# A change to a kernel

A Trainium2 kernel in Tile for eight cores. Each change is traced through the code before it is run; then its result is given, and at the end why.

## The inputs

From the reference program:

~~~python
kernel_name = 'mk_sandwich_d1_jaxref_r4_64e541'
~~~

The reference program's inputs, by name, type and shape, before any split over the cores:

~~~text
L0_attn_x: bfloat16 [2, 2048, 256]
L0_attn_Wq: bfloat16 [256, 256]
L0_attn_Wk: bfloat16 [256, 256]
L0_attn_Wv: bfloat16 [256, 256]
L0_attn_Wo: bfloat16 [256, 256]
L0_attn_q_norm_w: bfloat16 [16]
L0_attn_k_norm_w: bfloat16 [16]
L0_ffn_w1_w: bfloat16 [1024, 256]
L0_ffn_w1_s: bfloat16 [1024]
L0_ffn_w2_w: bfloat16 [1024, 256]
L0_ffn_w2_s: bfloat16 [1024]
L0_ffn_h1_w: bfloat16 [1024, 1024]
L0_ffn_h1_s: bfloat16 [1024]
L0_ffn_h2_w: bfloat16 [1024, 1024]
L0_ffn_h2_s: bfloat16 [1024]
L0_ffn_w3_w: bfloat16 [256, 1024]
L0_ffn_w3_s: bfloat16 [256]
~~~

## The kernel

This version passes the check below.

~~~python
import contextlib
import functools
import numpy as np
import ml_dtypes
import concourse.bass as bass
import concourse.tile as tile
from concourse import mybir
from concourse.libnrt import (
    TRN2_NUM_CORES_PER_NODE,
    PhysicalAddress,
    get_dma_mask_from_physical,
    logical_to_physical_core_id,
)
from concourse.kernels.custom_comms.subchip_allgather import CoreProgram, Write, plan as quad_plan
ACT = mybir.ActivationFunctionType
ALU = mybir.AluOpType
F32 = mybir.dt.float32
BF16 = mybir.dt.bfloat16
T, D, H, HD = 2048, 256, 16, 16
NCH = 4
WCUT = (1536, 1280)
HID = 1024
ALL8 = ("core_a", "core_b", "hbm")
GROUPS = [list(range(8))]
def input_shard_spec():
    return {
        "L0_attn_x": ("core_a", None, None),
        "L0_ffn_w1_w": (ALL8, None),
        "L0_ffn_w1_s": (ALL8,),
        "L0_ffn_w2_w": (ALL8, None),
        "L0_ffn_w2_s": (ALL8,),
        "L0_ffn_h1_w": (ALL8, None),
        "L0_ffn_h1_s": (ALL8,),
        "L0_ffn_h2_w": (ALL8, None),
        "L0_ffn_h2_s": (ALL8,),
        "L0_ffn_w3_w": (None, ALL8),
    }
@functools.cache
def chip_plan():
    node = TRN2_NUM_CORES_PER_NODE
    phys = [logical_to_physical_core_id(lg, 0, trn_type="TRN2") for lg in range(node)]
    progs = {}
    for lg, ps in enumerate(phys):
        first = lg - lg % 8
        masks = [(pd, get_dma_mask_from_physical(ps, pd)) for pd in phys[first : first + 8]]
        taken, writes = 0, {}
        for pd, mask in sorted(masks, key=lambda m: bin(m[1]).count("1")):
            mine = [e for e in range(16) if (mask & ~taken) >> e & 1][:2]
            assert len(mine) == 2
            engines = sum(1 << e for e in mine)
            taken |= engines
            writes[pd] = Write(pd, engines)
        progs[ps] = CoreProgram(ps, lg % 8, tuple(writes[pd] for pd, _ in masks))
    return tuple(progs[ph] for ph in range(node))
def _tables():
    inv = 1.0 / 10000.0 ** (np.arange(0, HD, 2, dtype=np.float32) / HD)
    fr = np.outer(np.arange(T, dtype=np.float32), inv).astype(np.float32)
    c, s = np.cos(fr), np.sin(fr)
    cos = np.concatenate([c, c], 1)
    sin = np.concatenate([-s, s], 1)
    cs = np.stack([cos, sin], 1)
    cs = cs.reshape(4, 4, 4, 32, 2, HD).transpose(2, 1, 3, 0, 4, 5)
    cs = cs.reshape(4, 128, NCH * 2 * HD)
    key = np.arange(128)[None, None, :]
    q = np.arange(32)[None, :, None] + 32 * np.arange(4)[:, None, None]
    m = np.where(key > q, -30000.0, 0.0)
    m = np.tile(m[:, None], (1, 4, 1, 1)).reshape(4, 128, 128)
    ident = np.eye(128)
    rep = np.tile(np.eye(32)[None, :, None, :], (4, 1, 4, 1)).reshape(128, 128)
    per_core = np.concatenate([cs, m], 2)
    rows = np.stack([cos, sin], 1).reshape(16, 128, 2 * HD).transpose(1, 0, 2).reshape(128, 512)
    return (
        per_core.astype(np.float32).astype(ml_dtypes.bfloat16),
        np.concatenate([ident, rep], 1).astype(ml_dtypes.bfloat16),
        rows.astype(np.float32).astype(ml_dtypes.bfloat16),
    )
def kernel(tc, ins, outs):
    nc = tc.nc
    x = ins["L0_attn_x"]
    out = outs[0]
    pc_np, id_np, rt_np = _tables()
    pc_dram = nc.inline_tensor(pc_np, name="per_core_tables")
    id_dram = nc.inline_tensor(id_np, name="ident_tables")
    rt_dram = nc.inline_tensor(rt_np, name="row_tables")
    ET = mybir.EngineType
    I32 = mybir.dt.int32
    pid = nc.sync.partition_id()
    r = nc.sync.snap(pid % 4)
    with tc.sbuf_pool(name="const", bufs=1) as const, tc.sbuf_pool(name="work", bufs=2) as work:
        nc.scalar.preload_act_table_set("natural_log_exp_and_others")
        nw = const.tile([128, 2, HD], BF16, name="nw")
        for n, w in enumerate(("q", "k")):
            nc.gpsimd.dma_start(
                out=nw[:, n, :], in_=ins[f"L0_attn_{w}_norm_w"][:].partition_broadcast(128)
            )
        xt = const.tile([128, NCH, D], BF16, name="xt")
        xv = x[0, :, :].rearrange("(j i r t) d -> r j i t d", j=4, i=4, r=4, t=32)
        tabs = const.tile([128, 128 + 128], BF16, name="tabs")
        idt = const.tile([128, 256], BF16, name="idt")
        nc.scalar.dma_start(out=idt[:], in_=id_dram[:, :])
        wqkv = const.tile([128, 2, 768], BF16, name="wqkv")
        for n, w in enumerate(("Wq", "Wk", "Wv")):
            nc.scalar.dma_start(
                out=wqkv[:, :, n * 256 : (n + 1) * 256],
                in_=ins["L0_attn_" + w][:, :].rearrange("(k p) o -> p k o", p=128),
            )
        for j in range(NCH):
            nc.sync.dma_start(
                out=xt[:, j, :],
                in_=xv[bass.ds(r, 1), j].rearrange("a i t d -> (a i) t d"),
            )
            if j == 0:
                nc.sync.dma_start(
                    out=tabs[:], in_=pc_dram[bass.ds(r, 1), :, :].rearrange("a p f -> (a p) f")
                )
        wo = const.tile([128, 2, 256], BF16, name="wo")
        wn = const.tile([128, 2816], BF16, name="wn")
        sc = const.tile([128, 6], BF16, name="sc")
        nc.sync.dma_start(out=wn[:, 0:256], in_=ins["L0_ffn_w1_w"][:, :])
        nc.sync.dma_start(out=wn[:, 256:512], in_=ins["L0_ffn_w2_w"][:, :])
        nc.sync.dma_start(out=wn[:, 512:1536], in_=ins["L0_ffn_h1_w"][:, :])
        nc.sync.dma_start(out=wn[:, 1536:2560], in_=ins["L0_ffn_h2_w"][:, :])
        nc.sync.dma_start(
            out=wn[:, 2560:2816].rearrange("p (k o) -> p k o", k=2),
            in_=ins["L0_ffn_w3_w"][:, :].rearrange("(k p) o -> p k o", p=128),
        )
        nc.sync.dma_start(out=wo[:], in_=ins["L0_attn_Wo"][:, :].rearrange("(k p) o -> p k o", p=128))
        for n, s in enumerate(("w1", "w2", "h1", "h2")):
            nc.gpsimd.dma_start(out=sc[:, n : n + 1], in_=ins[f"L0_ffn_{s}_s"][:].unsqueeze(1))
        nc.gpsimd.dma_start(out=sc[:, 4:6], in_=ins["L0_ffn_w3_s"][:].rearrange("(k p) -> p k", p=128))
        ident = idt[:, 0:128]
        irep = idt[:, 128:256].rearrange("p (g t) -> p g t", g=4)
        cs = tabs[:, 0:128].rearrange("p (j c d) -> p j c d", j=4, c=2)
        mk = tabs[:, 128:256]
        kr = [const.tile([128, 4, 4, 128], BF16, name=f"kr{j}") for j in range(NCH)]
        kt = [const.tile([128, 4, 4, 4, 32], BF16, name=f"kt{j}") for j in range(NCH)]
        vt = [const.tile([128, 4, H * 17], BF16, name=f"vt{j}") for j in range(NCH)]
        qt = const.tile([128, NCH, 4, 128], BF16, name="qt")
        snd = [const.tile([128, 512 + H * 17], BF16, name=f"snd{j}") for j in range(NCH)]
        qk = [const.tile([128, 2, H, 32], BF16, name=f"qk{j}") for j in range(NCH)]
        rope = const.tile([128, NCH, 2, 2, HD], BF16, name="rope")
        nws = const.tile([128, 2, HD], BF16, name="nws")
        wall = [const.tile([128, 8, n], BF16, name=f"wall{k}") for k, n in enumerate(WCUT)]
        wsnd = [const.tile([128, n], BF16, name=f"wsnd{k}") for k, n in enumerate(WCUT)]
        negm = const.tile([128, NCH, H], BF16, name="negm")
        x1 = const.tile([128, NCH, D], F32, name="x1")
        ao = const.tile([128, NCH, D], BF16, name="ao")
        yo = const.tile([128, NCH, D], BF16, name="yo")
        eps6 = const.tile([128, 1], F32, name="eps6")
        eps5 = const.tile([128, 1], F32, name="eps5")
        nc.vector.memset(eps6[:], 1e-6)
        nc.vector.memset(eps5[:], 1e-5)
        nc.vector.memset(negm[:], 0.0)
        for j in range(NCH):
            nc.vector.memset(kr[j][:], 0.0)
        for j in range(NCH):
            nc.gpsimd.memset(qk[j][:, :, :, 16:32], 0.0)
            nc.gpsimd.memset(qk[j][:, 1, :, 16:17], 1.0)
            nc.gpsimd.memset(snd[j][:, 512:].rearrange("p (h e) -> p h e", e=17)[:, :, 16:17], 1.0)
        flag = const.tile([128, 1], I32, name="flag")
        def norm_weights():
            nw2 = work.tile([128, 2, HD], F32, name="nw2")
            nmx = work.tile([128, 2], F32, name="nmx")
            nc.vector.tensor_mul(nw2[:], nw[:], nw[:])
            nc.vector.tensor_reduce(nmx[:], nw2[:], mybir.AxisListType.X, ALU.max)
            nc.vector.tensor_scalar(flag[:], nmx[:, 0:1], nmx[:, 1:2], 225.0, ALU.mult, ALU.is_gt)
            nc.vector.tensor_copy(nws[:, :, 0:8], nw[:, :, 8:16])
            nc.vector.tensor_copy(nws[:, :, 8:16], nw[:, :, 0:8])
            rope_tables(rope[:], cs, NCH)
        def rope_tables(dst, tab, rows):
            for c, w in enumerate((nw, nws)):
                nc.vector.tensor_mul(
                    dst[:, :, c],
                    tab[:, :, c, :].unsqueeze(2).to_broadcast([128, rows, 2, HD]),
                    w[:].unsqueeze(1).to_broadcast([128, rows, 2, HD]),
                )
        def rstd_of(dst, var, eps, scale=1.0):
            nc.scalar.activation(dst, var, ACT.Ln, bias=eps[:], scale=scale)
            nc.scalar.activation(dst, dst, ACT.Exp, scale=-0.5)
        def rstd_dve(var, n, scale, eps, tag):
            c = 0.703952253
            sv = 1.0 / (0.5 * c**3) ** 2
            v = work.tile([128, n], F32, name=f"v_{tag}")
            y = work.tile([128, n], F32, name=f"y_{tag}")
            a = work.tile([128, n], F32, name=f"a_{tag}")
            nc.vector.tensor_scalar(v[:], var, sv * scale, sv * eps, ALU.mult, ALU.add)
            nc.vector.tensor_scalar(
                y[:].bitcast(I32), v[:].bitcast(I32), -0.5, float(0x5F1FFFF9), ALU.mult, ALU.add
            )
            for k in (2.38924456, 3.0 / c**2):
                if n == 1:
                    nc.vector.scalar_tensor_tensor(a[:], y[:], v[:], y[:], ALU.mult, ALU.mult)
                else:
                    nc.vector.tensor_mul(a[:], y[:], y[:])
                    nc.vector.tensor_mul(a[:], a[:], v[:])
                nc.vector.scalar_tensor_tensor(y[:], a[:], k, y[:], ALU.subtract, ALU.mult)
            return y
        def ln(dst, src, tag, act=False):
            st = work.tile([128, 6], F32, name=f"st_{tag}")
            mv = work.tile([128, 2], F32, name=f"mv_{tag}")
            nc.vector.bn_stats(st[:], src)
            nc.vector.bn_aggr(mv[:], st[:])
            if act:
                y = work.tile([128, 1], F32, name=f"rs_{tag}")
                rstd_of(y[:], mv[:, 1:2], eps5)
            else:
                y = rstd_dve(mv[:, 1:2], 1, 1.0, 1e-5, tag)
            nc.vector.tensor_scalar(dst, src, mv[:, 0:1], y[:], ALU.subtract, ALU.mult)
        def head_rstd(uqk, act):
            u = uqk[:].rearrange("p n h d -> p (n h) d")
            sq = work.tile([128, 2 * H, HD], BF16, name="sq")
            if act:
                nc.scalar.activation(sq[:], u, ACT.Square)
            else:
                nc.vector.tensor_mul(sq[:], u, u)
            ss = work.tile([128, 2 * H], F32, name="ss")
            nc.vector.tensor_reduce(ss[:], sq[:], mybir.AxisListType.X, ALU.add)
            if act:
                rs = work.tile([128, 2 * H], F32, name="rsqk")
                rstd_of(rs[:], ss[:], eps6, scale=1.0 / HD)
            else:
                rs = rstd_dve(ss[:], 2 * H, 1.0 / HD, 1e-6, "qk")
            return rs
        def norm_rope(dst, uqk, rs, rp):
            u = uqk[:].rearrange("p n h d -> p (n h) d")
            un = work.tile([128, 2, H, HD], BF16, name="un")
            nc.vector.tensor_tensor(
                un[:].rearrange("p n h d -> p (n h) d"),
                u,
                rs[:].unsqueeze(2).to_broadcast([128, 2 * H, HD]),
                ALU.mult,
            )
            t1 = work.tile([128, 2, H, HD], BF16, name="t1")
            t2 = work.tile([128, 2, H, HD], BF16, name="t2")
            nc.vector.tensor_mul(t1[:], un[:], rp[:, 0].unsqueeze(2).to_broadcast([128, 2, H, HD]))
            for hf in range(2):
                o = slice(hf * 8, hf * 8 + 8)
                i = slice(8 - hf * 8, 16 - hf * 8)
                nc.vector.tensor_mul(
                    t2[:, :, :, o],
                    un[:, :, :, i],
                    rp[:, 1, :, o].unsqueeze(2).to_broadcast([128, 2, H, 8]),
                )
            nc.vector.tensor_add(dst[:, :, :, 0:16], t1[:], t2[:])
        def heads_transposed(tq, src):
            for g in range(4):
                nc.tensor.transpose(
                    tq[:, g, :], src[:, 4 * g : 4 * g + 4, :].rearrange("p h d -> p (h d)"), ident
                )
        qp = quad_plan(4, 0)
        xp = chip_plan()
        cc_kv, w_inc = {}, {}
        def to_dst(w, ap, sem):
            pa = PhysicalAddress.from_phys(w.dst)
            return bass.Dst(ap, rid=pa.rid, pnc=pa.pnc, write_sem=sem.sem)
        def send_kv(cc, chunks):
            for arm in tc.SwitchCoreId([ET.Pool], n=128):
                me = qp[arm.pa.phys]
                o = me.rank
                for n in chunks:
                    trs = []
                    for w in me.writes:
                        dst = lambda ap: to_dst(w, ap, cc.sems[n])
                        pieces = [
                            (
                                [snd[n][32 * hh : 32 * hh + 17, 0:512]],
                                [dst(kr[n][32 * hh : 32 * hh + 17, o, :, :].rearrange("p g t -> p (g t)"))],
                            )
                            for hh in range(4)
                        ]
                        for i in range(4):
                            pieces.append(
                                ([snd[n][32 * i : 32 * i + 32, 512:]], [dst(vt[n][32 * o : 32 * o + 32, i, :])])
                            )
                        trs.append(bass.RemoteDMATransfer(dma_engine_mask=w.engines, pieces=pieces))
                    cc.remote_dma_fused(trs)
        def send_w(cc, k):
            w_inc[k] = cc.remote_dma_broadcast_einops(
                wall[k][:], wsnd[k][:], remote_sem=cc.sems[NCH + k], repeat="R p f -> S p R f"
            )
        def wait_kv(cc, j):
            cc.wait_inc(cc.sems[j], 16, acquire=[kr[j][:], vt[j][:]])
            for g in range(4):
                nc.vector.tensor_copy(
                    kt[j][:, g].rearrange("p i o t -> p o i t"),
                    kr[j][:, :, g, :].rearrange("p o (i t) -> p o i t", i=4),
                )
        def wait_w(cc, k):
            cc.wait_inc(cc.sems[NCH + k], w_inc[k], acquire=[wall[k][:]])
        every = [const.tile([128, 2, 4, D], BF16, name=f"every{j}") for j in range(NCH)]
        outbound = contextlib.ExitStack()
        def open_out():
            cc_kv["out"] = outbound.enter_context(
                tc.collective(
                    replica_groups=GROUPS, shared_outs=[a[:] for a in every], sems=NCH, stream="out"
                )
            )
        def gather(j):
            cc = cc_kv["out"]
            for arm in tc.SwitchCoreId([ET.Pool], n=128):
                me = xp[arm.pa.phys]
                b, o = me.rank // 4, me.rank % 4
                trs = []
                for rank, w in enumerate(me.writes):
                    dst = lambda ap: to_dst(w, ap, cc.sems[j])
                    if rank == 0:
                        pieces = [
                            (
                                [yo[32 * i : 32 * i + 32, j, :]],
                                [dst(every[j][32 * o : 32 * o + 32, b, i, :])],
                            )
                            for i in range(4)
                        ]
                    else:
                        rows = slice(32 * o, 32 * o + 2)
                        pieces = [([yo[rows, j, 0:16]], [dst(every[j][rows, b, 0, 0:16])])]
                    trs.append(bass.RemoteDMATransfer(dma_engine_mask=w.engines, pieces=pieces))
                cc.remote_dma_fused(trs)
        def store(j):
            cc = cc_kv["out"]
            cc.wait_inc(cc.sems[j], 16, acquire=[every[j][:]])
            for b in range(2):
                (nc.scalar if b and j == 3 else nc.sync).dma_start(
                    out=out[b, :, :].rearrange("(j i p) d -> j p i d", j=4, i=4)[j], in_=every[j][:, b]
                )
        def load_flag():
            return nc.values_load(
                flag[0:1, 0:1],
                engines=[ET.SP, ET.PE, ET.Activation, ET.DVE],
                min_val=0,
                max_val=1,
            )
        def row_maxima(unsafe):
            mx = contextlib.ExitStack()
            mp = mx.enter_context(tc.sbuf_pool(name="mx", bufs=1))
            ka = mp.tile([128, 4, T], BF16, name="ka")
            qa = mp.tile([128, NCH, 4, 128], BF16, name="qa")
            with tc.If(unsafe > 0):
                rt = mp.tile([128, 16, 2, HD], BF16, name="rt")
                rr = mp.tile([128, 16, 2, 2, HD], BF16, name="rr")
                nc.sync.dma_start(out=rt[:].rearrange("p n c d -> p (n c d)"), in_=rt_dram[:, :])
                rope_tables(rr[:], rt[:], 16)
                buf = mp.tile([128, 2, H, 32], BF16, name="buf")
                nc.vector.memset(buf[:], 0.0)
                for n in range(0, 16 + NCH, 2):
                    c = 1 if n < 16 else 0
                    uqk = st([128, 2, H, HD], F32)
                    if n < 16:
                        xs = mp.tile([128, 2, D], BF16, name="xs")
                        nc.sync.dma_start(
                            out=xs[:], in_=x[0, 128 * n : 128 * n + 256, :].rearrange("(a p) d -> p a d", p=128)
                        )
                        src, rp = xs[:], rr[:, n : n + 2, :, 1]
                    else:
                        src, rp = xt[:, n - 16 : n - 14, :], rope[:, n - 16 : n - 14, :, 0]
                    for a in range(2):
                        xm = mp.tile([128, D], BF16, name="xm")
                        ln(xm[:], src[:, a], "x", True)
                        tp = ft([128, 2, 128], BF16)
                        for k in range(2):
                            nc.tensor.transpose(tp[:, k, :], xm[:, k * 128 : (k + 1) * 128], ident)
                        xmt = mp.tile([128, 2, 128], BF16, name="xmt")
                        nc.scalar.copy(xmt[:], tp[:])
                        for k in range(2):
                            nc.tensor.matmul(
                                uqk[:, a], xmt[:, k, :], wqkv[:, k, 256 * c : 256 * c + 256], start=k == 0, stop=k == 1
                            )
                    norm_rope(buf, uqk, head_rstd(uqk, True), rp.rearrange("p a c d -> p c a d"))
                    for a in range(2):
                        tq = st([128, 4, 128], BF16)
                        heads_transposed(tq, buf[:, a])
                        if n < 16:
                            nc.scalar.copy(ka[:, :, 128 * (n + a) : 128 * (n + a) + 128], tq[:])
                        else:
                            nc.scalar.copy(qa[:, n + a - 16], tq[:])
                cm = mp.tile([128, 4, 128], F32, name="cm")
                nc.vector.memset(cm[:], 0.0)
                for i in range(4):
                    rows = slice(32 * i, 32 * i + 32)
                    nc.vector.tensor_copy(cm[rows, i, :], mk[rows, :])
                    if i < 3:
                        nc.vector.memset(cm[rows, i + 1 :, :], -30000.0)
                mj = mp.tile([128, NCH, H, NCH], F32, name="mj")
                nc.vector.memset(mj[:], -3.0e38)
                for j in range(NCH):
                    for h in range(0, H, 2):
                        g = h // 4
                        for kj in range(j + 1):
                            sm = st([128, 2, 512], F32)
                            for a in range(2):
                                rows = slice(32 * (h % 4 + a), 32 * (h % 4 + a) + 32)
                                nc.tensor.matmul(
                                    sm[:, a, :],
                                    qa[rows, j, g, :],
                                    ka[rows, g, 512 * kj : 512 * kj + 512],
                                    start=True,
                                    stop=True,
                                )
                            if kj == j:
                                md = mp.tile([128, 2, 512], F32, name="md")
                                nc.vector.tensor_add(
                                    md[:],
                                    sm[:],
                                    cm[:].rearrange("p i t -> p (i t)").unsqueeze(1).to_broadcast([128, 2, 512]),
                                )
                            nc.vector.tensor_reduce(
                                mj[:, j, h : h + 2, kj],
                                (md if kj == j else sm)[:],
                                mybir.AxisListType.X,
                                ALU.max,
                            )
                nc.vector.tensor_reduce(negm[:], mj[:], mybir.AxisListType.X, ALU.max)
                nc.vector.tensor_scalar(negm[:], negm[:], -1.0, None, ALU.mult)
            mx.close()
        def project_v(j, xnt, pf, copy):
            uv = pf([128, H, HD], F32)
            for k in range(2):
                nc.tensor.matmul(uv[:], xnt[:, k, :], wqkv[:, k, 512:768], start=k == 0, stop=k == 1)
            copy(snd[j][:, 512:].rearrange("p (h e) -> p h e", e=17)[:, :, 0:16], uv[:])
        def project_qk(xnt, pf):
            uqk = pf([128, 2, H, HD], F32)
            for k in range(2):
                nc.tensor.matmul(uqk[:], xnt[:, k, :], wqkv[:, k, 0:512], start=k == 0, stop=k == 1)
            return uqk
        def normed(j, act):
            xn = work.tile([128, D], BF16, name="xn")
            ln(xn[:], xt[:, j, :], "x", act)
            return xn
        def x_transposed(xn, copy):
            tp = ft([128, 2, 128], BF16)
            for k in range(2):
                nc.tensor.transpose(tp[:, k, :], xn[:, k * 128 : (k + 1) * 128], ident)
            xnt = work.tile([128, 2, 128], BF16, name="xnt")
            copy(xnt[:], tp[:])
            return xnt
        def keys(j, pq):
            tk = pq([128, 4, 128], BF16)
            heads_transposed(tk, qk[j][:, 1])
            nc.vector.tensor_copy(snd[j][:, 0:512], tk[:].rearrange("p g t -> p (g t)"))
        def qkv(j):
            xn = normed(j, False)
            yield "lag", 2.5
            xnt = x_transposed(xn, nc.vector.tensor_copy)
            yield "pe", 0.2, 0.9
            yield "lag", 0.9
            up = project_qk(xnt, ft)
            uqk = const.tile([128, 2, H, HD], F32, name="uqk")
            nc.vector.tensor_copy(uqk[:], up[:])
            norm_rope(qk[j], uqk, head_rstd(uqk, False), rope[:, j])
            yield "pe", 0.6, 1.2
            project_v(j, xnt, ft, nc.vector.tensor_copy)
            yield "pe", 0.3, 0.9
            yield "lag", 5.0
            keys(j, ft)
            yield "pe", 0.3, 0.9
        def queries(j, pq):
            nc.vector.tensor_copy(qk[j][:, 0, :, 16], negm[:, j, :])
            tq = pq([128, 4, 128], BF16)
            heads_transposed(tq, qk[j][:, 0])
            return nc.vector.tensor_copy(qt[:, j], tq[:])
        with (
            tc.psum_pool(name="ps_s", bufs=3) as pss,
            tc.psum_pool(name="ps_o", bufs=1) as pso,
            tc.psum_pool(name="ps_f", bufs=1) as psf,
            contextlib.ExitStack() as stack,
        ):
            ft = lambda shape, dt: psf.tile(shape, dt, name="f")
            ot = lambda shape, dt: pso.tile(shape, dt, name="o_ps")
            st = lambda shape, dt: pss.tile(shape, dt, name="s_ps")
            def prepare(k, pf, copy):
                for b in range(0, WCUT[k] // 128, 8):
                    prepare_part(k, b, min(8, WCUT[k] // 128 - b), pf, copy)
            def prepare_part(k, b, m, pf, copy):
                tw = pf([128, m, 128], BF16)
                for q in range(m):
                    c = sum(WCUT[:k]) + 128 * (b + q)
                    nc.tensor.transpose(tw[:, q, :], wn[:, c : c + 128], ident)
                copy(wsnd[k][:, 128 * b : 128 * (b + m)], tw[:].rearrange("p a b -> p (a b)"))
            inbound = contextlib.ExitStack()
            cc_done = inbound.close
            cc_kv[0] = inbound.enter_context(
                tc.collective(
                    replica_groups=GROUPS,
                    shared_outs=[a[:] for a in kr + vt + wall],
                    sems=NCH + len(WCUT),
                    stream="in",
                )
            )
            cc = cc_kv[0]
            with tc.manual_schedule(engines={ET.Pool, ET.DVE, ET.Activation, ET.PE}):
                for n, (a, b) in enumerate(
                    ((0, 256), (256, 512), (512, 1536), (1536, 2560), (2560, 2688), (2688, 2816))
                ):
                    nc.gpsimd.tensor_scalar(
                        wn[:, a:b], wn[:, a:b], sc[:, n : n + 1], 0.5 if n == 1 else 1.0, ALU.mult, ALU.mult
                    )
                for j in range(NCH):
                    nc.gpsimd.memset(every[j][:], 0.0)
                copy = nc.scalar.copy
                xn0 = normed(0, True)
                norm_weights()
                xnt0 = x_transposed(xn0, copy)
                xn1 = normed(1, True)
                u0 = project_qk(xnt0, st)
                rs0 = head_rstd(u0, True)
                xnt1 = x_transposed(xn1, copy)
                project_v(0, xnt0, ot, copy)
                norm_rope(qk[0], u0, rs0, rope[:, 0])
                u1 = project_qk(xnt1, st)
                rs1 = head_rstd(u1, True)
                keys(0, st)
                unsafe = load_flag()
                project_v(1, xnt1, ot, copy)
                prepare(0, st, copy)
                norm_rope(qk[1], u1, rs1, rope[:, 1])
            row_maxima(unsafe)
            with tc.manual_schedule(engines={ET.Pool, ET.DVE, ET.Activation, ET.PE}):
                keys(1, st)
                queries(0, st)
                send_kv(cc, (0, 1))
                send_w(cc, 0)
                wait_kv(cc, 0)
            fp = stack.enter_context(tc.sbuf_pool(name="ffn", bufs=2))
            gp = stack.enter_context(tc.sbuf_pool(name="glu", bufs=1))
            ptp = stack.enter_context(tc.sbuf_pool(name="pt", bufs=3))
            order = tc.manual_schedule(engines={ET.PE, ET.Activation, ET.Pool})
            order.__enter__()
            wait_kv(cc, 1)
            def late_chunk(j):
                yield from qkv(j)
                send_kv(cc, (j,))
                acts["dve"] = queries(j, ft)
                acts["q", j] = True
                yield "pe", 0.3, 0.9
                yield "lag", 10.0
                if j == 2:
                    wait_w(cc, 1)
                with tc.issue_after(acts["dve"].ins):
                    wait_kv(cc, j)
                if j == 3:
                    cc_done()
                    open_out()
                acts["kv", j] = True
            acts, bank = {}, [ft]
            def scores(j, kb, pt):
                kj, ki = kb // 4, kb % 4
                lo = 32 * ki if kj == j else 0
                nq = 128 - lo
                sp = [pss.tile([128, 2, 512], F32, name="s_ps") for _ in range(2)]
                for g in range(4):
                    for hh in range(4):
                        rows = slice(32 * hh, 32 * hh + 32)
                        nc.tensor.matmul(
                            sp[hh // 2][:, hh % 2, g * nq : (g + 1) * nq],
                            kt[kj][rows, g, ki, :, :].rearrange("p o t -> p (o t)"),
                            qt[rows, j, g, lo:128],
                            start=g == 0,
                            stop=kj != j and g == 3,
                        )
                if kj == j:
                    for hh in range(4):
                        rows = slice(32 * hh, 32 * hh + 32)
                        nc.tensor.matmul(
                            sp[hh // 2][:, hh % 2, 0 : 4 * nq].rearrange("p (g q) -> p g q", g=4)[:, :, 0:32],
                            mk[rows, :],
                            irep[rows],
                            start=False,
                            stop=True,
                        )
                for u in range(2):
                    nc.scalar.activation(
                        pt[:, 2 * u : 2 * u + 2, :, lo:128],
                        sp[u][:, :, 0 : 4 * nq].rearrange("p b (g q) -> p b g q", g=4),
                        ACT.Exp,
                        scale=0.25,
                    )
            def values(j, kb, pt, o_ps):
                kj, ki = kb // 4, kb % 4
                last = kb == 4 * j + 3
                for hh in range(4):
                    for g in range(4):
                        h = 4 * g + hh
                        nc.tensor.matmul(
                            o_ps[:, h, :],
                            pt[:, hh, g, :],
                            vt[kj][:, ki, h * 17 : h * 17 + 17],
                            start=kb == 0 and h == 0,
                            stop=last and h == 15,
                        )
                if last:
                    rl = work.tile([128, H], F32, name="rl")
                    nc.vector.reciprocal(rl[:], o_ps[:, :, 16])
                    nc.vector.tensor_tensor(
                        ao[:, j, :].rearrange("p (h d) -> p h d", d=HD),
                        o_ps[:, :, 0:16],
                        rl[:].unsqueeze(2).to_broadcast([128, H, HD]),
                        ALU.mult,
                    )
            def transposed(src, name):
                tp = ft([128, 2, 128], BF16)
                for k in range(2):
                    nc.tensor.transpose(tp[:, k, :], src[:, k * 128 : (k + 1) * 128], ident)
                dst = work.tile([128, 2, 128], BF16, name=name)
                acts["dve"] = nc.vector.tensor_copy(dst[:], tp[:])
                return dst
            def project(j):
                yield "lag", 1.3
                aot = transposed(ao[:, j, :], "aot")
                yield "pe", 0.2, 0.9
                yield "lag", 0.9
                wo_ps = ft([128, D], F32)
                for k in range(2):
                    nc.tensor.matmul(wo_ps[:], aot[:, k, :], wo[:, k, :], start=k == 0, stop=k == 1)
                ws = work.tile([128, D], F32, name="ws")
                nc.vector.tensor_copy(ws[:], wo_ps[:])
                yl = work.tile([128, D], F32, name="yl")
                ln(yl[:], ws[:], "wo")
                nc.vector.tensor_add(x1[:, j, :], yl[:], xt[:, j, :])
                xn = work.tile([128, D], BF16, name="xn2")
                ln(xn[:], x1[:, j, :], "x1")
                yield "pe", 0.3, 0.9
                yield "lag", 6.5
                acts["x", j] = transposed(xn[:], "xnt2")
                yield "pe", 0.2, 0.9
                yield "lag", 0.9
            def glu(j):
                xnt = acts["x", j]
                a1 = fp.tile([128, 8, 128], BF16, name="a1")
                for hf in range(2):
                    for n in range(2):
                        p = bank[0]([128, 4, 128], F32)
                        for o in range(4):
                            for k in range(2):
                                nc.tensor.matmul(
                                    p[:, o, :],
                                    wall[0][:, 4 * hf + o, n * 256 + k * 128 : n * 256 + k * 128 + 128],
                                    xnt[:, k, :],
                                    start=k == 0,
                                    stop=k == 1,
                                )
                        if n == 0:
                            h1 = gp.tile([128, 4, 128], F32, name="h1")
                            acts["dve"] = nc.vector.tensor_copy(h1[:], p[:])
                            th = gp.tile([128, 4, 128], F32, name="th")
                            nc.scalar.activation(th[:], h1[:], ACT.Tanh, scale=0.5)
                            sl = gp.tile([128, 4, 128], F32, name="sl")
                            nc.vector.scalar_tensor_tensor(sl[:], th[:], 1.0, h1[:], ALU.add, ALU.mult)
                            yield "pe", 0.53, 1.2
                            yield "lag", 2.0
                        else:
                            acts["dve"] = nc.vector.tensor_mul(a1[:, 4 * hf : 4 * hf + 4, :], sl[:], p[:])
                            yield "pe", 0.53, 1.4
                yield "lag", 1.4
                acts["a1", j] = a1
            def hidden(j, layer):
                src = acts[f"a{layer + 1}", j]
                if j < 3:
                    pre = fp.tile([128, 8, 128], F32, name="pre")
                else:
                    dst = fp.tile([128, 8, 128], BF16, name=f"a{layer + 2}")
                for hf in range(2):
                    p = bank[0]([128, 4, 128], F32)
                    for o in range(4):
                        for k in range(8):
                            base = 128 * k + 512 * (1 - layer)
                            nc.tensor.matmul(
                                p[:, o, :],
                                wall[layer][:, 4 * hf + o, base : base + 128],
                                src[:, k, :],
                                start=k == 0,
                                stop=k == 7,
                            )
                        if o < 3:
                            yield "hold", 0.53, 0
                    if j < 3:
                        acts["dve"] = nc.vector.tensor_copy(pre[:, 4 * hf : 4 * hf + 4, :], p[:])
                    else:
                        nc.scalar.activation(dst[:, 4 * hf : 4 * hf + 4, :], p[:], ACT.Gelu)
                    yield "pe", 0.53, 1.2
                if j < 3:
                    acts["pre", j] = pre
                    yield "lag", 1.2
                    yield "gelu", layer
                else:
                    acts[f"a{layer + 2}", j] = dst
                    yield "lag", 0.8
            def gelu(j, layer):
                dst = fp.tile([128, 8, 128], BF16, name=f"a{layer + 2}")
                nc.scalar.activation(dst[:], acts["pre", j][:], ACT.Gelu)
                acts[f"a{layer + 2}", j] = dst
            def down(j):
                a3 = acts["a3", j]
                f_ps = ft([128, D], F32)
                for k in range(8):
                    nc.tensor.matmul(f_ps[:], a3[:, k, :], wall[1][:, k, 1024:1280], start=k == 0, stop=k == 7)
                fs = work.tile([128, D], F32, name="ws")
                nc.vector.tensor_copy(fs[:], f_ps[:])
                yl = work.tile([128, D], F32, name="yl")
                ln(yl[:], fs[:], "f")
                nc.vector.tensor_add(yo[:, j, :], yl[:], x1[:, j, :])
                yield "pe", 1.1, 0.9
                gather(j)
                yield "lag", 6.0
                store(j)
            def row_chunk(j):
                yield from project(j)
                if j == 0:
                    wait_w(cc, 0)
                yield from glu(j)
                yield from hidden(j, 0)
                yield from hidden(j, 1)
                yield from down(j)
            class Filler:
                def __init__(self):
                    self.t = 0.0
                    self.tasks = []
                    self.held = None
                    self.behind = 2.0
                    self.room = 0.0
                    self.single, self.free = True, 0.0
                def add(self, j):
                    self.tasks.append([j, row_chunk(j), self.t, None, 0.0])
                def step(self):
                    if self.held is None and self.t < self.free:
                        return None
                    for task in [self.held] if self.held else list(self.tasks):
                        while task[3] is None and task[2] <= self.t:
                            what, *arg = next(task[1], ("end",))
                            if what == "end":
                                self.tasks.remove(task)
                                break
                            if what == "lag":
                                task[2] = max(task[2], task[4] + arg[0])
                            elif what == "gelu":
                                task[3] = arg[0]
                            else:
                                self.held = task if what == "hold" else None
                                task[4] = self.t + arg[0]
                                if self.single:
                                    self.free = task[4] + arg[1]
                                return arg[0]
                    return None
                def fill(self, span, own):
                    start = self.t
                    self.room = min(self.room, 0.6) + span - own
                    while self.room > 0.25:
                        cost = self.step()
                        if cost is None:
                            break
                        self.room -= cost
                        self.t += cost
                    self.t = max(self.t + own, start + span)
                def require(self, key, done):
                    for task in list(self.tasks):
                        if task[0] == key:
                            while not acts.get(done) and next(task[1], None):
                                pass
                def stuck(self):
                    rows = [t for t in self.tasks if t[0] in range(NCH)]
                    return any(t[3] is not None for t in rows) and not any(
                        t[3] is None and t[2] <= self.t + 1.0 for t in rows
                    )
                def window(self):
                    did = [t for t in self.tasks if t[3] is not None]
                    for n, t in enumerate(did):
                        gelu(t[0], t[3])
                        t[2], t[3] = self.t + self.behind + 2.0 + n, None
                def finish(self):
                    while self.tasks:
                        cost = self.step()
                        if cost is not None:
                            self.t += cost
                        elif any(t[3] is not None for t in self.tasks):
                            self.window()
                        elif self.tasks:
                            self.t = min(t[2] for t in self.tasks)
            blocks = [(j, kb) for j in range(NCH) for kb in range(4 * (j + 1))]
            def late_weights():
                for b, m in ((0, 8), (8, 2)):
                    prepare_part(1, b, m, ft, nc.vector.tensor_copy)
                    yield "pe", 0.11 * m, 0.9
                send_w(cc, 1)
            def late_queries():
                queries(1, ft)
                acts["q", 1] = True
                yield "pe", 0.3, 0.9
            fill = Filler()
            fill.tasks.append([("send", 1), late_queries(), 0.0, None, 0.0])
            fill.tasks.append(["w", late_weights(), 12.0, None, 0.0])
            for j in (2, 3):
                fill.tasks.append([("send", j), late_chunk(j), 9.0 * (j - 2), None, 9.0 * (j - 2)])
            pts, o_tiles = {}, {}
            for n in range(len(blocks) + 1):
                span = 0.4
                if n < len(blocks):
                    j, kb = blocks[n]
                    if j > 0 and kb == 0:
                        fill.require(("send", j), ("q", j))
                    if j > 1 and kb == 4 * j:
                        fill.require(("send", j), ("kv", j))
                    pt = pts[n] = ptp.tile([128, 4, 4, 128], BF16, name="pt")
                    lo = 32 * (kb % 4) if kb // 4 == j else 0
                    if lo:
                        nc.gpsimd.memset(pt[:, :, :, 0:lo], 0.0)
                    scores(j, kb, pt)
                    span = 0.1 + 1.71 * (128 - lo) / 128
                    print("ZZ", j, kb, round(fill.t,1), round(fill.room,1), fill.free, [(t[0], round(t[2],1), t[3]) for t in fill.tasks])
                    if fill.stuck():
                        fill.window()
                        span += 3.5
                    fill.fill(span, 0.85)
                if n > 0:
                    pj, pkb = blocks[n - 1]
                    if pkb == 0:
                        o_tiles[pj] = pso.tile([128, H, 17], F32, name="o_ps")
                    values(pj, pkb, pts.pop(n - 1), o_tiles[pj])
                    if pkb == 4 * pj + 3:
                        fill.add(pj)
            fill.behind, fill.single, fill.free = 0.5, False, 0.0
            bank[0] = st
            fill.finish()
            outbound.close()
            order.__exit__(None, None, None)
~~~

## The check

Each version is built for the chip and then run in the instruction-level simulator with its race detector on. The run must end, and the outputs must be finite and agree with the reference within bounds. A version can fail by a data race, a semaphore race, a deadlock, NaN or inf, wrong values, a read of memory that it has not written, or a refusal by the build. The simulator fills memory that was never written with NaN and refuses most reads of bytes that still belong to an earlier tile. Tile gives a tile its slot at its first write; tiles of one tag take their slots in the order in which the code first writes them, while other ready work may be reordered; a deadlock over slots is found when the kernel is built. The race detector takes semaphore waits and drains, with what follows from them, as order. Queue order serves between TensorE's matmuls and transposes, except in the row-tile case below; on another engine it does not order a compute instruction's write after an earlier compute instruction's read, whatever the distance. It also counts as data races, when nothing orders them, two engines on one PSUM bank and 32-partition quadrant, reads included; two matmuls from different row tiles of one tiling mode into one bank and quadrant; and two Pool instructions in which different Q7 cores both read or both write the same 16 partitions, the cores being counted from each operand's start partition. A wait on an engine's compute instruction covers its earlier compute instructions. Most reads of SBUF or PSUM bytes last written under another tensor's name are refused, padding included.

## Change 1, to the kernel above

~~~diff
--- before.py
+++ after.py
@@ -654,7 +654,8 @@
                 acts["a1", j] = a1
             def hidden(j, layer):
                 src = acts[f"a{layer + 1}", j]
-                if j < 3:
+                direct = acts.get("tail")
+                if not direct:
                     pre = fp.tile([128, 8, 128], F32, name="pre")
                 else:
                     dst = fp.tile([128, 8, 128], BF16, name=f"a{layer + 2}")
@@ -672,12 +673,12 @@
                             )
                         if o < 3:
                             yield "hold", 0.53, 0
-                    if j < 3:
+                    if not direct:
                         acts["dve"] = nc.vector.tensor_copy(pre[:, 4 * hf : 4 * hf + 4, :], p[:])
                     else:
                         nc.scalar.activation(dst[:, 4 * hf : 4 * hf + 4, :], p[:], ACT.Gelu)
                     yield "pe", 0.53, 1.2
-                if j < 3:
+                if not direct:
                     acts["pre", j] = pre
                     yield "lag", 1.2
                     yield "gelu", layer
@@ -741,15 +742,20 @@
                                 return arg[0]
                     return None
                 def fill(self, span, own):
-                    start = self.t
+                    self.end = self.t + span
                     self.room = min(self.room, 0.6) + span - own
+                    self.pieces()
+                    self.t += 0.45
+                def pieces(self):
                     while self.room > 0.25:
                         cost = self.step()
                         if cost is None:
                             break
                         self.room -= cost
                         self.t += cost
-                    self.t = max(self.t + own, start + span)
+                def more(self):
+                    self.pieces()
+                    self.t = max(self.t + 0.4, self.end)
                 def require(self, key, done):
                     for task in list(self.tasks):
                         if task[0] == key:
@@ -766,13 +772,14 @@
                         gelu(t[0], t[3])
                         t[2], t[3] = self.t + self.behind + 2.0 + n, None
                 def finish(self):
+                    self.tasks.sort(key=lambda t: (0, 3, 2, 1).index(t[0]))
                     while self.tasks:
+                        if any(t[3] is not None for t in self.tasks):
+                            self.window()
                         cost = self.step()
                         if cost is not None:
                             self.t += cost
-                        elif any(t[3] is not None for t in self.tasks):
-                            self.window()
-                        elif self.tasks:
+                        elif self.tasks and all(t[3] is None for t in self.tasks):
                             self.t = min(t[2] for t in self.tasks)
             blocks = [(j, kb) for j in range(NCH) for kb in range(4 * (j + 1))]
             def late_weights():
@@ -814,10 +821,13 @@
                     if pkb == 0:
                         o_tiles[pj] = pso.tile([128, H, 17], F32, name="o_ps")
                     values(pj, pkb, pts.pop(n - 1), o_tiles[pj])
+                    if n < len(blocks):
+                        fill.more()
                     if pkb == 4 * pj + 3:
                         fill.add(pj)
             fill.behind, fill.single, fill.free = 0.5, False, 0.0
             bank[0] = st
+            acts["tail"] = True
             fill.finish()
             outbound.close()
             order.__exit__(None, None, None)
~~~

### Trace

1. The hunks in order.
   - `hidden`, three places: the test `j < 3` becomes `direct = acts.get("tail")`, read when the generator starts. It selects `pre` plus a later `gelu`, or a direct Gelu into `a2`/`a3`. These are tags of `fp` (`bufs=2`).
   - `fill` is split into `pieces` and `more`, and time now advances by 0.45, then by 0.4 or up to `self.end`.
   - `finish` sorts the tasks by `(0, 3, 2, 1)` and runs `window` first.
   - The main loop calls `fill.more()` after `values`.
   - `acts["tail"] = True` is set before `finish`.
   No buffer, semaphore or shape is new. Besides the choice in `hidden`, what changes is issue order on PE, Activation and Pool, which `manual_schedule` fixes.

2. Question: does the sort raise on keys such as `("send", 3)` or `"w"`? The clock decides. A piece with `single` sets `free`, so one non-held piece runs per gap. Blocks cost 1.81, 1.3825, 0.955 or 0.5275.
   - n=0: `late_queries` takes 0.3 and t ends at 0.75. It is removed at n=1.
   - n=2, 4, 5, 8: chunk 2 runs its pieces. Row 0 is added at t=5.84.
   - n=9, 10: the weight pieces (0.88, 0.22) run. At n=12 `require` runs chunk 2's queries, `send_w(cc, 1)` is issued and "w" is removed. Row 1 is added at t=18.54.
   - n=15, t=22.16: chunk 2 does `wait_w(cc, 1)` and `wait_kv`, and ends.
   - n=27, t=42.17: chunk 3 does `wait_kv`, `cc_done()`, `open_out()`, and ends.
   All four are gone before `finish`, so the sort sees only row indices. Closed.

3. Question: is `wall[1]` read, or `gather` called, too early? Row 0 calls `wait_w(cc, 0)` at n=16, before `cc_done` at n=27. Row 0's `hidden(0, 0)` runs from n=24 to n=28 and yields `"gelu"` at n=29. Its second layer cannot start without a window, and the clock shows none in the main loop: at n=30 and n=31 a row is still eligible, and so on to n=39. So `hidden(0, 1)` and every `gather` fall in `finish`, after `wait_w(cc, 1)` and `open_out`. Closed.

4. State at `finish`, t about 64.61.
   - Row 0: `pre` is full and its gelu pending.
   - Row 1: in `glu`, first half of `a1` written, second half's `sl` computed.
   - Row 2 (added at n=24): first `n == 0` piece of `glu` issued at n=39, t=63.23.
   - Row 3: just added.

5. Question: `gp` has `bufs=1`. Row 2's `sl` needs the slot that row 1's `sl` still holds. Does that already close a cycle? In `finish`, `window` issues `gelu(0, 0)`. Row 3 issues its first transpose (t=64.81). Row 3 then waits until 65.71, and row 2 until 65.76 by `yield "lag", 2.0`. Row 1 was eligible at 63.88, so its `tensor_mul(a1...)` piece comes next, ahead of row 2's. `sl` is released without needing anything behind it. Closed.

6. Continuing `finish` by hand, with `single` false and holds keeping four pieces of one half together:
   - 65.71 to 67.07: row 3 projection, row 2 second and third `glu` pieces.
   - 67.07 to 69.19: row 1 `hidden(1, 0)` half 0. `tail` is set, so Activation writes `a2` of row 1.
   - 69.19 to 73.43: row 0 `hidden(0, 1)`, both halves. This is the last reader of row 0's `a2`.
   - then row 3's second transpose and row 2's last `glu` piece, to 74.16.
   - 74.16 to 76.28: row 1 `hidden(1, 0)` half 1; then `down(0)` to 77.38 and row 3 `glu` piece to 77.91.
   - 77.91 to 80.03: row 2 `hidden(2, 0)` half 0 writes row 2's `a2`, taking the slot freed by row 0.
   - row 3 `glu` pieces two and three, to 81.09; `a1` of row 3 takes row 1's released slot.
   - 81.09 to 83.21: row 2 `hidden(2, 0)` half 1.
   - row 3's last `glu` piece, to 83.74; its lag ends at 85.14.
   Both slots of `a2` now belong to rows 1 and 2.

7. Who runs next? At 83.74 row 3 waits until 85.14 and row 2 until 84.01. Row 1, eligible since 77.08, issues `hidden(1, 1)` half 0, to 85.86. Half 1 of that layer still reads all eight `src[:, k, :]` of row 1's `a2`, so that slot stays held. The sort now puts row 3 ahead: 85.14 <= 85.86, so `hidden(3, 0)` starts, both halves, to 90.10.

8. Question: can row 3's `nc.scalar.activation(dst[...], p[:], ACT.Gelu)` get a slot? Its `dst` is a third `a2`. Row 1's is released only after `hidden(1, 1)` half 1, and row 2's only after `hidden(2, 1)`. Neither has fully been issued.
   - At 90.10 row 3 waits until 90.90, so row 2 issues `hidden(2, 1)` half 0, to 92.22. Half 1 still reads row 2's `a2`.
   - At 92.22 row 3 (90.90) is first again and issues `hidden(3, 1)`, whose matmuls read row 3's `a2`.
   On PE the order is therefore: `hidden(3, 1)`, and behind it the last readers of `a2` of rows 1 and 2. On Activation row 3's Gelu stands ahead of row 2's second-layer Gelu and waits for the slot.

9. Could the scheduler reorder around it? `order` covers `{ET.PE, ET.Activation, ET.Pool}`, so both engines involved keep the written order. The vector engine is free, but it reads no `a2`. The cycle is: row 3's Gelu waits for an `a2` slot; the slot waits for matmuls of row 1 or row 2; those stand on PE behind `hidden(3, 1)`, which waits for row 3's Gelu. The three `s_ps` slots fill as well (row 3's two halves and row 2's half 0), which only tightens it. No DMA or remote core takes part.

10. Remaining places. The direct Gelu reads PSUM and writes SBUF on Activation, which the Trainium skill's PSUM page allows. `pre` is written only by row 0's first layer here, then read by `gelu(0, 0)`. `finish` itself terminates, since every task reaches `end`. These close.

11. Weighing: the cycle over `fp`'s two `a2` slots follows from the fixed issue order and is met when slots are assigned, before any simulation. Serving row 3 ahead of rows 1 and 2, while both hold an `a2`, brings it about. The hand-run clock could be off by a piece somewhere, but row 3 needs a third `a2` while older rows keep theirs unless row 1 or row 2 finishes its second layer first. The forecast is a deadlock over slots found at the build.

Verdict before the run: it deadlocks (chance of passing: 6 in 100).

### Result

The version deadlocked.

~~~text
concourse.bass_interp.DeadlockException: Deadlock detected!
Tile a2_4510 (needed by I-4544, InstActivation from kernel.py::679) is waiting for a slot of tag 'a2' (without tag= or offset=, a tile's tag is its name) of pool 'ffn' (bufs=2); all of that tag's slots are held by a2_4043, a2_4368.
If the tiles on a line above must be live at the same time, raise bufs= for their tag or give some of them another tag.
Core 0, ins I-4578, InstActivation from kernel.py::679 deadlocked waiting for instruction I-4544, InstActivation from kernel.py::679 to start in instruction I-4578
Core 0, ins I-4613, InstActivation from kernel.py::679 deadlocked waiting for instruction I-4578, InstActivation from kernel.py::679 to start in instruction I-4613
Core 0, ins I-4616, InstMatmult from kernel.py::667 deadlocked waiting for instruction I-4544, InstActivation from kernel.py::679 to complete in instruction I-4616
Core 0, ins I-4617, InstMatmult from kernel.py::667 deadlocked waiting for instruction I-4544, InstActivation from kernel.py::679 to complete in instruction I-4617
Core 0, ins I-4617, InstMatmult from kernel.py::667 deadlocked waiting for instruction I-4616, InstMatmult from kernel.py::667 to start in instruction I-4617
Core 0, ins I-4618, InstMatmult from kernel.py::667 deadlocked waiting for instruction I-4617, InstMatmult from kernel.py::667 to start in instruction I-4618
Core 0, ins I-4620, InstMatmult from kernel.py::667 deadlocked waiting for instruction I-457
~~~

## Trying a fix

Steps 8 and 9 found this fault. I-4544, the Activation at kernel.py::679 that needs a2_4510, is likely row 3's first-layer Gelu; a2_4043 and a2_4368 are likely rows 1 and 2. Row 3 needs its own a2 storage, and likewise its own a3.

~~~diff
--- before.py
+++ after.py
@@ -657,7 +657,7 @@
                 direct = acts.get("tail")
                 if not direct:
-                    pre = fp.tile([128, 8, 128], F32, name="pre")
+                    pre = gp.tile([128, 8, 128], F32, name="pre")
                 else:
-                    dst = fp.tile([128, 8, 128], BF16, name=f"a{layer + 2}")
+                    dst = (gp if j == 3 else fp).tile([128, 8, 128], BF16, name=f"a{layer + 2}")
                 for hf in range(2):
                     p = bank[0]([128, 4, 128], F32)
~~~

Row 3's a2 and a3 sit in gp, so rows 0 to 2 share fp's pairs, and row 0 frees its slot before row 2 writes. Without the a3 part, row 3 would meet a3 of rows 1 and 2. Two tiles of 2048 bytes are paid for by a single 4096-byte pre, which only row 0 uses. The total stays equal. The hand clock and the reordered gathers remain the risk, a modest one. Chance of passing: 86 in 100.

The patched version passed the check.

The patched version passes the check, so both slot tags resolve in its issue order; it was not run on a chip. It cures the fault by giving row 3 storage of its own, with the sort and the direct Gelu kept. It gives up the second `pre` slot, and no run tested that part alone. The row names, marked likely, remain guesses at left-out lines. The sharing still rests on the clock: another order among rows 0 to 2 could fill `fp`'s pairs again.

## Why change 1 failed

A tile's first write waits until a slot of its tag is free, and on an engine that `manual_schedule` lists everything behind that write on the same engine waits too. Here `fp` has `bufs=2`, and by the trace row 3's `a2` was first written ahead of the last reads of both older `a2` tiles in the fixed order of PE and Activation. The former kernel kept rows in the order added, and in `finish` opened a window only when nothing could step. That order kept two slots enough in its run.

On a chip. The build stops while the instructions are being ordered, so no program exists and nothing reaches a chip.

The trace in hindsight. Step 8 decided it and holds, with the fixed order of step 9. The message's order fits it: three Gelus, which step 8 makes two of row 3 and one of row 2, then matmuls that wait for the first. The clock of step 6 recounts: 67.07 to 69.19 is four times 0.53, and in step 7 85.14 is 83.74 plus 1.4. The result settles the doubt of step 11 so far as slot and order go. The row names of the held tiles stay likely, as the message prints only their ids. Step 8 names only `a2`; by the same clock `a3` would have run short next, with rows 1 and 2 holding theirs when row 3 writes. No run showed that second shortage alone.

To carry over. When a change reorders interleaved generators under a fixed engine order, count the tiles of each tag still in use at every first write. Where they fill the tag's slots, check that the last use of at least one of them does not wait, directly or through another engine, behind that write.
